# Attention and FFN output accumulated feature-major in PSUM, then copied and transposed back through a shared job bank before the residual add

A Trainium2 kernel in raw Bass, reviewed for correctness before it was run.

## The reference

~~~python
import numpy as np
import jax
import jax.numpy as jnp
def _softmax(x, axis=-1):
    return jax.nn.softmax(x, axis=axis)
def _gelu(x):
    return jax.nn.gelu(x, approximate=True)
def _silu(x):
    return jax.nn.silu(x)
def _sigmoid(x):
    return jax.nn.sigmoid(x)
def _layernorm(x, axis=-1, eps=1e-05):
    m = jnp.mean(x, axis=axis, keepdims=True)
    v = jnp.var(x, axis=axis, keepdims=True)
    return (x - m) / jnp.sqrt(v + eps)
def _scatter_add(tgt, idx, src, axis=0):
    return tgt.at[idx].add(src)
def _segment_sum(src, seg, n):
    return jax.ops.segment_sum(src, seg, n)
kernel_name = 'mk_prb_d1_jaxref_r8_894094'
def setup_inputs(seed: int=0):
    np.random.seed(seed)
    _w = jnp.asarray
    def _L0_attn_setup():
        import jax, jax.numpy as jnp
        import numpy as np
        B, S, E, H, Dh = (2, 256, 128, 16, 64)
        key = jax.random.key(seed)
        ks = jax.random.split(key, 8)
        w = 0.02
        return {'x': jax.random.normal(ks[0], (B, S, E), jnp.float32), 'Wq': jax.random.normal(ks[1], (H, Dh, E), jnp.float32) * w, 'bq': jax.random.normal(ks[2], (H, Dh), jnp.float32) * w, 'Wk': jax.random.normal(ks[3], (H, Dh, E), jnp.float32) * w, 'bk': jax.random.normal(ks[4], (H, Dh), jnp.float32) * w, 'Wv': jax.random.normal(ks[5], (H, Dh, E), jnp.float32) * w, 'bv': jax.random.normal(ks[6], (H, Dh), jnp.float32) * w, 'proj': jax.random.normal(ks[7], (H * Dh, E), jnp.float32) * w}
    _L0_attn_in = _L0_attn_setup()
    def _L0_ffn_setup():
        import jax, jax.numpy as jnp
        import numpy as np
        B, C, D, O = (4, 512, 128, 128)
        PROJ = 32
        RANKS = [1, 2, 4, 8]
        E = len(RANKS)
        CLAMP_MAX = float(np.log(1.0 / 0.01))
        def _l2norm(v, axis):
            return v / jnp.maximum(jnp.linalg.norm(v, axis=axis, keepdims=True), 1e-12)
        key = jax.random.key(seed)
        ks = jax.random.split(key, 16)
        inp = {'x': jax.random.normal(ks[0], (B, C, D), dtype=jnp.float32), 'W': jax.random.normal(ks[1], (O, D), dtype=jnp.float32) / np.sqrt(D), 'Wp': jax.random.normal(ks[2], (PROJ, D), dtype=jnp.float32) / np.sqrt(D), 'bp': jnp.zeros((PROJ,), dtype=jnp.float32), 'sim': jax.random.normal(ks[3], (PROJ, E), dtype=jnp.float32) * 0.01, 'temp': jnp.full((1,), np.log(1.0 / 0.5), dtype=jnp.float32)}
        for i, r in enumerate(RANKS):
            inp[f'Wd{i}'] = jax.random.normal(ks[4 + 2 * i], (r, D), dtype=jnp.float32) / r
            inp[f'Wu{i}'] = jax.random.normal(ks[5 + 2 * i], (O, r), dtype=jnp.float32) * 0.01
        return inp
    _L0_ffn_in = _L0_ffn_setup()
    _d = {'L0_attn_x': _L0_attn_in['x'], 'L0_attn_Wq': _L0_attn_in['Wq'], 'L0_attn_bq': _L0_attn_in['bq'], 'L0_attn_Wk': _L0_attn_in['Wk'], 'L0_attn_bk': _L0_attn_in['bk'], 'L0_attn_Wv': _L0_attn_in['Wv'], 'L0_attn_bv': _L0_attn_in['bv'], 'L0_attn_proj': _L0_attn_in['proj'], 'L0_ffn_W': _L0_ffn_in['W'], 'L0_ffn_Wp': _L0_ffn_in['Wp'], 'L0_ffn_bp': _L0_ffn_in['bp'], 'L0_ffn_sim': _L0_ffn_in['sim'], 'L0_ffn_temp': _L0_ffn_in['temp'], 'L0_ffn_Wd0': _L0_ffn_in['Wd0'], 'L0_ffn_Wu0': _L0_ffn_in['Wu0'], 'L0_ffn_Wd1': _L0_ffn_in['Wd1'], 'L0_ffn_Wu1': _L0_ffn_in['Wu1'], 'L0_ffn_Wd2': _L0_ffn_in['Wd2'], 'L0_ffn_Wu2': _L0_ffn_in['Wu2'], 'L0_ffn_Wd3': _L0_ffn_in['Wd3'], 'L0_ffn_Wu3': _L0_ffn_in['Wu3']}
    _x0 = _d['L0_attn_x']
    _d['L0_attn_x'] = jax.random.normal(jax.random.fold_in(jax.random.key(seed), 1), (16, 512, 128), dtype=_x0.dtype)
    del _x0
    return _d
def reference(L0_attn_x, L0_attn_Wq, L0_attn_bq, L0_attn_Wk, L0_attn_bk, L0_attn_Wv, L0_attn_bv, L0_attn_proj, L0_ffn_W, L0_ffn_Wp, L0_ffn_bp, L0_ffn_sim, L0_ffn_temp, L0_ffn_Wd0, L0_ffn_Wu0, L0_ffn_Wd1, L0_ffn_Wu1, L0_ffn_Wd2, L0_ffn_Wu2, L0_ffn_Wd3, L0_ffn_Wu3):
    def _L0_attn_ref(x, Wq, bq, Wk, bk, Wv, bv, proj):
        import jax, jax.numpy as jnp
        import numpy as np
        B, S, E, H, Dh = (2, 256, 128, 16, 64)
        b, s, e = x.shape
        h, dh, _ = Wq.shape
        scale = jnp.sqrt(jnp.asarray(dh, x.dtype))
        q = jnp.einsum('bse,hde->bhsd', x, Wq) + bq[None, :, None, :]
        k = jnp.einsum('bse,hde->bhsd', x, Wk) + bk[None, :, None, :]
        v = jnp.einsum('bse,hde->bhsd', x, Wv) + bv[None, :, None, :]
        causal = jnp.triu(jnp.ones((s, s), bool), 1)
        scores = jnp.einsum('bhsd,bhtd->bhst', q, k) / scale
        scores = jnp.where(causal[None, None], -jnp.inf, scores)
        att = jax.nn.softmax(scores, axis=-1) / scale
        z = jnp.einsum('bhst,bhtd->bhsd', att, v)
        z = z.reshape(b, s, h * dh)
        return z @ proj
    def _L0_ffn_ref(x, W, Wp, bp, sim, temp, Wd0, Wu0, Wd1, Wu1, Wd2, Wu2, Wd3, Wu3):
        import jax, jax.numpy as jnp
        import numpy as np
        B, C, D, O = (4, 512, 128, 128)
        PROJ = 32
        RANKS = [1, 2, 4, 8]
        E = len(RANKS)
        CLAMP_MAX = float(np.log(1.0 / 0.01))
        def _l2norm(v, axis):
            return v / jnp.maximum(jnp.linalg.norm(v, axis=axis, keepdims=True), 1e-12)
        base = jnp.einsum('bcd,od->bco', x, W)
        xf = x.reshape(-1, x.shape[-1])
        proj = _l2norm(xf @ Wp.T + bp, axis=1)
        simn = _l2norm(sim, axis=0)
        scale = jnp.exp(jnp.minimum(temp, CLAMP_MAX))
        logits = proj @ simn * scale
        lw = jax.nn.softmax(logits, axis=1)
        top1 = jnp.argmax(lw, axis=1)
        ret = jnp.where(jnp.arange(E)[None, :] == top1[:, None], lw, 0.0)
        ret = ret.reshape(x.shape[0], x.shape[1], E)
        downs = (Wd0, Wd1, Wd2, Wd3)
        ups = (Wu0, Wu1, Wu2, Wu3)
        l = jnp.stack([jnp.einsum('bcr,or->bco', jnp.einsum('bcd,rd->bcr', x, d), u) for d, u in zip(downs, ups)], axis=2)
        res = jnp.sum(ret[..., None] * l, axis=2)
        return base + res
    x = L0_attn_x
    xn = _layernorm(x, axis=-1)
    x = x + _L0_attn_ref(xn, L0_attn_Wq, L0_attn_bq, L0_attn_Wk, L0_attn_bk, L0_attn_Wv, L0_attn_bv, L0_attn_proj) + _L0_ffn_ref(xn, L0_ffn_W, L0_ffn_Wp, L0_ffn_bp, L0_ffn_sim, L0_ffn_temp, L0_ffn_Wd0, L0_ffn_Wu0, L0_ffn_Wd1, L0_ffn_Wu1, L0_ffn_Wd2, L0_ffn_Wu2, L0_ffn_Wd3, L0_ffn_Wu3)
    return x
_drawn_inputs = setup_inputs
def setup_inputs(seed=0):
    import zlib
    import numpy as np
    out = dict(_drawn_inputs(seed))
    spreads = {'L0_ffn_bp': (0.0, 0.8)}
    factors = {'L0_attn_Wq': 8.0,
     'L0_attn_bq': 8.0,
     'L0_attn_Wk': 8.0,
     'L0_attn_bk': 8.0,
     'L0_attn_Wv': 8.0,
     'L0_attn_bv': 8.0,
     'L0_attn_proj': 8.0,
     'L0_ffn_Wp': 3.079,
     'L0_ffn_sim': 2.981,
     'L0_ffn_Wd0': 3.469,
     'L0_ffn_Wu0': 3.253,
     'L0_ffn_Wd1': 5.642,
     'L0_ffn_Wu1': 5.608,
     'L0_ffn_Wd2': 7.971,
     'L0_ffn_Wu2': 7.913,
     'L0_ffn_Wd3': 8.0,
     'L0_ffn_Wu3': 8.0}
    for name, (base, spread) in spreads.items():
        noise = np.random.default_rng([zlib.crc32(name.encode()), seed]).standard_normal(out[name].shape)
        drawn = base * np.exp(spread * noise) if base else spread * noise
        out[name] = jnp.asarray(drawn.astype(out[name].dtype))
    for name, factor in factors.items():
        out[name] = (out[name] * factor).astype(out[name].dtype)
    return out
~~~

## The kernel before

This version passed the check below.

~~~python
from contextlib import ExitStack
import concourse.bass as bass
from concourse import mybir
F32 = mybir.dt.float32
F32R = mybir.dt.float32r
ALU = mybir.AluOpType
ACT = mybir.ActivationFunctionType
AX_X = mybir.AxisListType.X
P = 128
NBATCH, S, E = 16, 512, 128
H, DH = 16, 64
NPAIR = H // 2
NBLK = S // P
RANKS = (1, 2, 4, 8)
NEXP = len(RANKS)
RSUM = sum(RANKS)
PROJ = 32
NRD = PROJ + RSUM
RPAD = 48
LN_EPS = 1e-5
CLAMP_MAX = 4.605170185988092
L2_EPS = 1e-12
INV_SCALE = 1.0 / DH ** 0.5
MASKED = -1e30
HUGE = 3e38
UNITS = NPAIR * NBLK
QUAD = 4
NQUAD = H // QUAD
ROWS = S // H
LAG_T = 3
LAG_PV = (8, 10)
LAG_Z = (9, 11)
LAG_OUT = 15
NROT = 4
JOBS = {}
LEAD = {"k": NBLK, "q": NBLK + 1}
for _p in range(NPAIR):
    for _kind in LEAD:
        JOBS[(NBLK * _p - LEAD[_kind]) % UNITS] = (_kind, _p)
JOBS[6] = ("router", 0)
JOBS[25] = ("xt", 0)
JOBS[26] = ("gated", 0)
V_STEPS = (29, 30, 1, 5, 9, 13, 17, 21)
for _n, _s in enumerate(V_STEPS):
    JOBS[_s] = ("v", _n)
AHEAD = (25, 27, 28, 29, 30, 31)
KEY_STEPS = sorted(_s for _s in JOBS if JOBS[_s][0] == "k")
HI_KINDS = ("q", "k", "xt")
STEP_ROUTER, STEP_GATED = 6, 26
STEP_FINAL, STEP_BASE, STEP_LORA = 12, 13, 29
STEP_STATS, STEP_NORM = 17, 22
R_CHAIN = 19
R_FIRST = 2 * (STEP_ROUTER + 2)
def bank_of(s):
    return s % 2
def count_jobs(s, kinds=None):
    jobs = [j for j in JOBS if bank_of(j) == bank_of(s) and (kinds is None or JOBS[j][0] in kinds)]
    return len([j for j in jobs if j in AHEAD]) + len([j for j in jobs if j <= s]), len(jobs)
class Counts:
    def __init__(self, eng, b):
        self.eng, self.b, self.base = eng, b, {}
    def at(self, per_batch, k):
        if isinstance(self.b, int):
            return self.b * per_batch + k
        if per_batch not in self.base:
            self.base[per_batch] = self.eng.snap(self.b * per_batch)
        return self.base[per_batch] + k if k else self.base[per_batch]
    def fixed(self, value):
        if not isinstance(value, int):
            self.eng.compute_val(value)
        return value
    def head(self, s, h):
        return self.at(2 * UNITS, 2 * s + h + 1)
    def unit(self, s):
        return self.at(UNITS, s + 1)
    def values(self, p, h):
        return self.at(H, 2 * p + h + 1)
    def quad(self, g):
        return self.at(NQUAD, g + 1)
    def job(self, s, back=0):
        n, per_batch = count_jobs(s)
        return self.at(per_batch, n - back * per_batch)
    def hi(self, s, back=0):
        n, per_batch = count_jobs(s, HI_KINDS)
        return self.at(per_batch, n - back * per_batch)
def due(s, lag, every, first, tail):
    n, rest = divmod(s - lag, every)
    return None if rest or (first and n < 0) or (tail and n >= 0) else n
def wait(eng, semaphore, value):
    if not isinstance(value, int) or value > 0:
        eng.wait_ge(semaphore, value)
def own(h):
    return slice(DH * h, DH * h + DH)
def other(h):
    return own(1 - h)
def width(s):
    return P * (s % NBLK + 1)
def build(nc, x, Wq, bq, Wk, bk, Wv, bv, proj, W, Wp, bp, sim, temp, Wd, Wu, out):
    with ExitStack() as ctx:
        def sb(name, shape, dt=F32):
            return ctx.enter_context(nc.sbuf_tensor(name, shape, dt))
        def psum(name):
            return ctx.enter_context(nc.psum_tensor(name, [P, S], F32))
        def sem(name):
            return ctx.enter_context(nc.semaphore(name))
        scores = [psum(f"scores{h}") for h in range(2)]
        ptp = [psum(f"ptp{h}") for h in range(2)]
        zp = psum("zp")
        outp = psum("outp")
        jobp = [psum(f"jobp{n}") for n in range(2)]
        weight_banks = [*scores, *ptp, zp, outp]
        w_in = [sb(f"w_in{n}", [P, NPAIR, E]) for n in range(3)]
        w_hi = [sb(f"w_hi{n}", [P, H * DH], F32R) for n in range(3)]
        w_lo = [sb(f"w_lo{n}", [P, H * DH], F32R) for n in range(3)]
        projs = sb("projs", [P, NPAIR, E])
        small_in = sb("small_in", [P, 4, P])
        wt = sb("wt", [P, E])
        wrd = sb("wrd", [P, NRD])
        wut = sb("wut", [RSUM, E])
        bqk = sb("bqk", [P, 2 * NPAIR])
        bv_b = sb("bv_b", [P, H * DH])
        bv8 = sb("bv8", [P, H * DH])
        bp_b = sb("bp_b", [P, PROJ])
        sim_b = sb("sim_b", [P, PROJ, NEXP])
        sim_sq = sb("sim_sq", [P, PROJ, NEXP])
        sim_unit = sb("sim_unit", [P, NEXP, PROJ])
        simn = sb("simn", [P, NEXP, PROJ])
        sim_norm = sb("sim_norm", [P, 4, NEXP])
        temp_b = sb("temp_b", [P, 1])
        temp_c = sb("temp_c", [P, 1])
        gate_scale = sb("gate_scale", [P, 1])
        ident = sb("ident", [P, P])
        mask = sb("mask", [P, S])
        power = sb("power", [P, 2, NBLK])
        xin = sb("xin", [P, NBLK, E])
        stats = sb("stats", [P, NBLK, 6])
        meanvar = sb("meanvar", [P, NBLK, 2])
        eps = sb("eps", [P, NBLK])
        var_eps = sb("var_eps", [P, NBLK])
        rstd = sb("rstd", [P, NBLK])
        xn = sb("xn", [P, NBLK, E])
        xt = sb("xt", [P, S])
        xt_hi = sb("xt_hi", [P, S], F32R)
        xt_lo = sb("xt_lo", [P, S], F32R)
        xres = sb("xres", [P, NBLK, E])
        osb = sb("osb", [P, NBLK, E])
        q_parts = sb("q_parts", [P, 2, 2, S], F32R)
        k_twice = sb("k_twice", [P, 2, 2, S], F32R)
        k_lo = sb("k_lo", [P, 2, S], F32R)
        v_sb = sb("v_sb", [P, NBLK, H * DH])
        sm = sb("sm", [P, 2, 2, S])
        nmax = sb("nmax", [P, NROT, 2])
        den = sb("den", [P, NROT, 2])
        rden = sb("rden", [P, NROT, 2])
        prob = sb("prob", [P, NROT, 2, S])
        pt = sb("pt", [P, 2, 2, NBLK, S])
        zs = sb("zs", [P, 2, QUAD, NPAIR, ROWS])
        u = sb("u", [P, NBLK, PROJ])
        dn = sb("dn", [P, NBLK, RSUM])
        usq = sb("usq", [P, NBLK, PROJ])
        unorm = sb("unorm", [P, 4, NBLK])
        uprod = sb("uprod", [P, NBLK, NEXP, PROJ])
        lg = sb("lg", [P, 7, NBLK, NEXP])
        row = sb("row", [P, 5, NBLK])
        gated = sb("gated", [P, NBLK, RSUM])
        gated_t = sb("gated_t", [RSUM, S])
        w_loaded = [sem(f"w_loaded{n}") for n in range(3)]
        small_loaded = sem("small_loaded")
        xin_loaded = sem("xin_loaded")
        xres_loaded = sem("xres_loaded")
        out_stored = sem("out_stored")
        zeroed = sem("zeroed")
        k_copied = sem("k_copied")
        consts_ready = sem("consts_ready")
        wbank_ready = sem("wbank_ready")
        w_hi_ready = sem("w_hi_ready")
        w_lo_ready = sem("w_lo_ready")
        small_bank_ready = sem("small_bank_ready")
        small_ready = sem("small_ready")
        setup_chain = sem("setup_chain")
        simsq_ready = sem("simsq_ready")
        simnorm_ready = sem("simnorm_ready")
        temp_ready = sem("temp_ready")
        gate_scale_ready = sem("gate_scale_ready")
        ln_chain = sem("ln_chain")
        var_ready = sem("var_ready")
        rstd_ready = sem("rstd_ready")
        xn_ready = sem("xn_ready")
        s_ready = sem("s_ready")
        sm_ready = sem("sm_ready")
        p_ready = sem("p_ready")
        r_ready = sem("r_ready")
        pn_ready = sem("pn_ready")
        t_ready = sem("t_ready")
        pt_ready = [sem(f"pt_ready{h}") for h in range(2)]
        pv_ready = sem("pv_ready")
        z_ready = sem("z_ready")
        o_ready = sem("o_ready")
        final_ready = sem("final_ready")
        job_ready = [sem(f"job_ready{n}") for n in range(2)]
        job_hi = [sem(f"job_hi{n}") for n in range(2)]
        job_done = [sem(f"job_done{n}") for n in range(2)]
        unorm_ready = sem("unorm_ready")
        unorm_root = sem("unorm_root")
        lg_ready = sem("lg_ready")
        lg_exp = sem("lg_exp")
        gated_ready = sem("gated_ready")
        r_chain = sem("r_chain")
        block = ctx.enter_context(nc.Block())
        n_small = 2 + 2 * NEXP + 7
        @block.sync
        def _(sp):
            def tok(t):
                return t.rearrange("(n p) e -> p n e", p=P)
            sp.dma_start(xin[:], tok(x[0])).then_inc(xin_loaded, 16)
            for n, w in enumerate((Wq, Wk, Wv)):
                sp.dma_start(w_in[n][:], w.rearrange("(c a) d e -> (a d) c e", a=2)).then_inc(w_loaded[n], 16)
            sp.dma_start(small_in[:, 0, :], W).then_inc(small_loaded, 16)
            sp.dma_start(small_in[0:PROJ, 1, :], Wp).then_inc(small_loaded, 16)
            r0 = 0
            for n, r in enumerate(RANKS):
                sp.dma_start(small_in[PROJ + r0:PROJ + r0 + r, 1, :], Wd[n]).then_inc(small_loaded, 16)
                sp.dma_start(small_in[:, 2, r0:r0 + r], Wu[n]).then_inc(small_loaded, 16)
                r0 += r
            for n, t in enumerate((bq, bk)):
                sp.dma_start(small_in[NPAIR * n:NPAIR * (n + 1), 3, :],
                             t.rearrange("(c a) d -> c (a d)", a=2)).then_inc(small_loaded, 16)
            sp.dma_start(bv_b[:], bv.rearrange("h d -> (h d)").partition_broadcast(P)).then_inc(small_loaded, 16)
            sp.dma_start(bp_b[:], bp.partition_broadcast(P)).then_inc(small_loaded, 16)
            sp.dma_start(sim_b[:].rearrange("p a b -> p (a b)"),
                         sim.rearrange("a b -> (a b)").partition_broadcast(P)).then_inc(small_loaded, 16)
            sp.dma_start(temp_b[:], temp.partition_broadcast(P)).then_inc(small_loaded, 16)
            sp.dma_start(projs[:], proj.rearrange("(c p) e -> p c e", p=P)).then_inc(small_loaded, 16)
            def rows(t, b):
                if isinstance(b, int):
                    return tok(t[b])
                return t[bass.ds(b, 1), :, :].rearrange("o (n p) e -> p (o n) e", p=P)
            def copy_keys(c, s):
                n = JOBS[s][1]
                sp.wait_ge(job_hi[bank_of(s)], c.hi(s))
                for h in range(2):
                    sp.dma_start(k_twice[other(h), h, n % 2, :].bitcast(F32),
                                 k_twice[own(h), h, n % 2, :].bitcast(F32)).then_inc(k_copied, 16)
            def batch(b):
                c = Counts(sp, b)
                first, last = b == 0 if isinstance(b, int) else False, b is last_batch
                if not last:
                    sp.wait_ge(xn_ready, c.at(1, 1))
                    sp.dma_start(xin[:], rows(x, b + 1)).then_inc(xin_loaded, 16)
                for s in KEY_STEPS:
                    if s < STEP_FINAL:
                        copy_keys(c, s)
                if not first:
                    sp.wait_ge(final_ready, c.at(1, 0))
                    sp.dma_start(rows(out, b - 1), osb[:]).then_inc(out_stored, 16)
                    sp.wait_ge(out_stored, c.at(16, 0))
                sp.dma_start(xres[:], rows(x, b)).then_inc(xres_loaded, 16)
                for s in KEY_STEPS:
                    if s >= STEP_FINAL and not (last and s in AHEAD):
                        copy_keys(c, s)
            last_batch = NBATCH - 1
            copy_keys(Counts(sp, -1), KEY_STEPS[-1])
            batch(0)
            with sp.Fori(1, last_batch) as b:
                batch(b)
            batch(last_batch)
            sp.wait_ge(final_ready, NBATCH)
            sp.dma_start(tok(out[last_batch]), osb[:]).then_inc(out_stored, 16)
            sp.wait_ge(out_stored, 16 * NBATCH)
        @block.gpsimd
        def _(pool):
            nc.gpsimd.memset(ident[:], 0.0).then_inc(zeroed, 1)
            nc.gpsimd.memset(mask[:], 0.0).then_inc(zeroed, 1)
            nc.gpsimd.memset(power[:, 0, :], -0.5).then_inc(zeroed, 1)
            nc.gpsimd.memset(power[:, 1, :], 0.5).then_inc(zeroed, 1)
            pool.wait_ge(zeroed, 4)
            nc.gpsimd.affine_select(out=ident[:], in_=ident[:], compare_op=ALU.not_equal, fill=1.0,
                                    base=0, pattern=[[-1, P]], channel_multiplier=1).then_inc(consts_ready, 1)
            for odd in range(2):
                pool.wait_ge(consts_ready, 1 + odd)
                diagonal = mask[64 * odd:64 * odd + 64, S - P:S]
                nc.gpsimd.affine_select(out=diagonal, in_=diagonal, compare_op=ALU.is_ge, fill=MASKED,
                                        base=odd, pattern=[[-1, P]], channel_multiplier=2).then_inc(consts_ready, 1)
            def root(c):
                pool.wait_ge(var_ready, c.at(1, 2))
                nc.gpsimd.tensor_tensor(rstd[:], var_eps[:], power[:, 0, :], ALU.pow).then_inc(rstd_ready, 1)
            pool.wait_ge(consts_ready, 3)
            root(Counts(pool, -1))
            pool.wait_ge(simsq_ready, 1)
            nc.gpsimd.tensor_tensor(sim_norm[:, 1, :], sim_norm[:, 0, :], power[:, 1, 0:NEXP], ALU.pow)\
                .then_inc(simnorm_ready, 1)
            def normalise(c, s):
                pool.wait_ge(r_ready, c.unit(s))
                for h in range(2):
                    part = prob[:, s % NROT, h, 0:width(s)]
                    scale = rden[:, s % NROT, h:h + 1].to_broadcast([P, width(s)])
                    nc.gpsimd.tensor_tensor(part, part, scale, ALU.mult).then_inc(pn_ready, 1)
            def batch(b, last):
                c = Counts(pool, b)
                for s in range(UNITS):
                    if s == STEP_ROUTER + 4:
                        pool.wait_ge(unorm_ready, c.at(1, 1))
                        nc.gpsimd.tensor_tensor(unorm[:, 1, :], unorm[:, 0, :], power[:, 1, :], ALU.pow)\
                            .then_inc(unorm_root, 1)
                    if s == STEP_STATS + 3 and not last:
                        root(c)
                    normalise(c, s)
            batch(0, False)
            with pool.Fori(1, NBATCH - 1) as b:
                batch(b, False)
            batch(NBATCH - 1, True)
        @block.scalar
        def _(act):
            for n, bank in enumerate(weight_banks):
                act.wait_ge(wbank_ready, n + 1)
                nc.scalar.activation(w_hi[n // 2][:, S * (n % 2):S * (n % 2) + S], bank[:], ACT.Copy)\
                    .then_inc(w_hi_ready, 1)
            act.wait_ge(temp_ready, 1)
            nc.scalar.activation(gate_scale[:], temp_c[:], ACT.Exp).then_inc(gate_scale_ready, 1)
            def job(c, s, back=0):
                kind, n = JOBS[s]
                bank = bank_of(s)
                if kind not in HI_KINDS:
                    return
                act.wait_ge(job_ready[bank], c.job(s, back))
                if kind == "xt":
                    nc.scalar.activation(xt_hi[:], jobp[bank][:], ACT.Copy)
                    nc.scalar.activation(xt[:], jobp[bank][:], ACT.Copy).then_inc(job_hi[bank], 1)
                else:
                    dst, col = (q_parts, n) if kind == "q" else (k_twice, NPAIR + n)
                    for h in range(2):
                        done = nc.scalar.activation(dst[own(h), h, n % 2, :], jobp[bank][own(h), :], ACT.Identity,
                                                    bias=bqk[own(h), col:col + 1])
                    done.then_inc(job_hi[bank], 1)
            def evacuate_z(c, p, h):
                act.wait_ge(pv_ready, c.values(p, h))
                if p % 2 == 0 and h == 0:
                    wait(act, o_ready, c.quad(p // 2 - 2))
                src = zp[:, S // 2 * h:S // 2 * (h + 1)].rearrange("p (r c) -> p c r", c=NPAIR)
                nc.scalar.activation(zs[:, p // 2 % 2, 2 * (p % 2) + h, :, :], src, ACT.Copy).then_inc(z_ready, 1)
            def exponentials(c, s):
                for h in range(2):
                    act.wait_ge(sm_ready, c.head(s, h))
                    wait(act, t_ready, c.head(s - NROT, h))
                    nc.scalar.activation(prob[:, s % NROT, h, 0:width(s)], sm[:, s % 2, h, 0:width(s)], ACT.Exp,
                                         bias=nmax[:, s % NROT, h:h + 1], scale=-1.0,
                                         accum_out=den[:, s % NROT, h:h + 1]).then_inc(p_ready, 1)
            def evacuate_pt(c, s):
                act.wait_ge(t_ready, c.head(s, 0))
                i, p = s % NBLK, s // NBLK
                if i == 0:
                    wait(act, pv_ready, c.values(p - 2, 0))
                src = ptp[0][:, 0:width(s)].rearrange("p (j q) -> p j q", q=P)
                nc.scalar.activation(pt[:, p % 2, 0, 0:i + 1, P * i:P * i + P], src, ACT.Copy)\
                    .then_inc(pt_ready[0], 1)
            act.wait_ge(small_ready, 4)
            for s in AHEAD:
                job(Counts(act, -1), s)
            def step(c, s, first=False, last=False, tail=False):
                for h in range(2):
                    p = due(s, LAG_Z[h], NBLK, first, tail)
                    if p is not None:
                        evacuate_z(c, p, h)
                if not tail:
                    if s - 1 in JOBS and not (last and s - 1 in AHEAD):
                        job(c, s - 1)
                    if s == 0 and not first:
                        job(c, UNITS - 1, back=1)
                    if s == STEP_ROUTER + 8:
                        act.wait_ge(lg_ready, c.at(1, 1))
                        nc.scalar.activation(lg[:, 3, :, :], lg[:, 2, :, :], ACT.Exp).then_inc(lg_exp, 1)
                unit = due(s, LAG_T, 1, first, tail)
                if unit is not None:
                    evacuate_pt(c, unit)
                if not tail:
                    exponentials(c, s)
            def batch(b, first, last):
                c = Counts(act, b)
                for s in range(UNITS):
                    step(c, s, first, last)
            batch(0, True, False)
            with act.Fori(1, NBATCH - 1) as b:
                batch(b, False, False)
            batch(NBATCH - 1, False, True)
            c = Counts(act, NBATCH)
            for s in range(STEP_FINAL):
                step(c, s, tail=True)
        @block.vector
        def _(dve):
            def statistics(c, part):
                if part == 0:
                    dve.wait_ge(xin_loaded, c.at(16, 32))
                    for n in range(NBLK):
                        last = nc.vector.bn_stats(stats[:, n, :], xin[:, n, :])
                    last.then_inc(ln_chain, 1)
                if part == 1:
                    dve.wait_ge(ln_chain, c.at(2, 3))
                    nc.vector.memset(eps[:], LN_EPS)
                    for n in range(NBLK):
                        last = nc.vector.bn_aggr(meanvar[:, n, :], stats[:, n, :])
                    last.then_inc(ln_chain, 1)
                if part == 2:
                    dve.wait_ge(ln_chain, c.at(2, 4))
                    nc.vector.tensor_tensor(var_eps[:], meanvar[:, :, 1], eps[:], ALU.add).then_inc(var_ready, 1)
            def layernorm(c, half):
                dve.wait_ge(rstd_ready, c.at(1, 2))
                for n in range(2 * half, 2 * half + 2):
                    done = nc.vector.tensor_scalar(xn[:, n, :], xin[:, n, :], meanvar[:, n, 0:1], rstd[:, n:n + 1],
                                                   ALU.subtract, ALU.mult)
                if half == 1:
                    done.then_inc(xn_ready, 1)
            def job(c, s, back=0):
                kind, n = JOBS[s]
                bank = bank_of(s)
                src = jobp[bank]
                if kind in HI_KINDS:
                    dve.wait_ge(job_hi[bank], c.hi(s, back))
                else:
                    dve.wait_ge(job_ready[bank], c.job(s, back))
                if kind in ("q", "k"):
                    hi, col = (q_parts, n) if kind == "q" else (k_twice, NPAIR + n)
                    for h in range(2):
                        lo = q_parts[other(h), h, n % 2, :] if kind == "q" else k_lo[own(h), n % 2, :]
                        done = nc.vector.scalar_tensor_tensor(
                            out=lo, in0=src[own(h), :], scalar=bqk[own(h), col:col + 1],
                            in1=hi[own(h), h, n % 2, :].bitcast(F32), op0=ALU.add, op1=ALU.subtract)
                elif kind == "xt":
                    done = nc.vector.tensor_tensor(xt_lo[:], src[:], xt_hi[:].bitcast(F32), ALU.subtract)
                elif kind == "v":
                    cols = slice(S * (n // NBLK), S * (n // NBLK) + S)
                    done = nc.vector.scalar_tensor_tensor(
                        out=v_sb[:, n % NBLK, cols], in0=src[:], scalar=INV_SCALE, in1=bv8[:, cols],
                        op0=ALU.mult, op1=ALU.add)
                elif kind == "router":
                    rd = src[:, 0:NBLK * RPAD].rearrange("p (n r) -> p n r", r=RPAD)
                    nc.vector.tensor_tensor(u[:], rd[:, :, 0:PROJ],
                                            bp_b[:].unsqueeze(1).to_broadcast([P, NBLK, PROJ]), ALU.add)
                    done = nc.vector.tensor_copy(dn[:], rd[:, :, PROJ:NRD])
                else:
                    done = nc.vector.tensor_copy(gated_t[:], src[0:RSUM, :])
                done.then_inc(job_done[bank], 1)
            before = Counts(dve, -1)
            for part in range(3):
                statistics(before, part)
            for half in range(2):
                layernorm(before, half)
            links = [0]
            def link(ins):
                links[0] += 1
                ins.then_inc(setup_chain, 1)
                dve.wait_ge(setup_chain, links[0])
            for n, bank in enumerate(weight_banks):
                dve.wait_ge(w_hi_ready, n + 1)
                cols = slice(S * (n % 2), S * (n % 2) + S)
                nc.vector.tensor_tensor(w_lo[n // 2][:, cols], bank[:], w_hi[n // 2][:, cols].bitcast(F32),
                                        ALU.subtract).then_inc(w_lo_ready, 1)
            dve.wait_ge(small_bank_ready, 1)
            small = jobp[1]
            nc.vector.tensor_copy(wt[:], small[:, 0:P]).then_inc(small_ready, 1)
            nc.vector.tensor_copy(wrd[:], small[:, P:P + NRD]).then_inc(small_ready, 1)
            nc.vector.tensor_copy(wut[:], small[0:RSUM, 2 * P:3 * P]).then_inc(small_ready, 1)
            nc.vector.tensor_copy(bqk[:], small[:, 3 * P:3 * P + 2 * NPAIR]).then_inc(small_ready, 1)
            nc.vector.tensor_scalar(temp_c[:], temp_b[:], CLAMP_MAX, None, ALU.min).then_inc(temp_ready, 1)
            nc.vector.tensor_scalar(bv8[:], bv_b[:], INV_SCALE, None, ALU.mult)
            link(nc.vector.tensor_tensor(sim_sq[:], sim_b[:], sim_b[:], ALU.mult))
            nc.vector.tensor_reduce(sim_norm[:, 0, :], sim_sq[:].rearrange("p a b -> p b a"), AX_X, ALU.add)\
                .then_inc(simsq_ready, 1)
            dve.wait_ge(simnorm_ready, 1)
            link(nc.vector.tensor_scalar(sim_norm[:, 2, :], sim_norm[:, 1, :], L2_EPS, None, ALU.max))
            link(nc.vector.reciprocal(sim_norm[:, 3, :], sim_norm[:, 2, :]))
            link(nc.vector.tensor_tensor(sim_unit[:], sim_b[:].rearrange("p a b -> p b a"),
                                         sim_norm[:, 3, :].unsqueeze(2).to_broadcast([P, NEXP, PROJ]), ALU.mult))
            dve.wait_ge(gate_scale_ready, 1)
            link(nc.vector.tensor_scalar(simn[:], sim_unit[:], gate_scale[:, 0:1], None, ALU.mult))
            for s in AHEAD:
                job(before, s)
            def reciprocals(c, s):
                dve.wait_ge(p_ready, c.head(s, 1))
                nc.vector.reciprocal(rden[:, s % NROT, :], den[:, s % NROT, :]).then_inc(r_ready, 1)
            def maximum(c, s):
                cols = width(s)
                for h in range(2):
                    scored, read = c.fixed(c.head(s, h)), c.fixed(c.head(s - 2, h))
                    dve.wait_ge(consts_ready, 3)
                    dve.wait_ge(s_ready, scored)
                    wait(dve, p_ready, read)
                    nc.vector.tensor_tensor_reduce(
                        out=sm[:, s % 2, h, 0:cols], in0=scores[h][:, 0:cols], in1=mask[:, S - cols:S],
                        scale=-INV_SCALE, scalar=HUGE, op0=ALU.add, op1=ALU.min,
                        accum_out=nmax[:, s % NROT, h:h + 1]).then_inc(sm_ready, 1)
            def evacuate_pt(c, s):
                dve.wait_ge(t_ready, c.head(s, 1))
                i, p = s % NBLK, s // NBLK
                if i == 0:
                    wait(dve, pv_ready, c.values(p - 2, 1))
                src = ptp[1][:, 0:width(s)].rearrange("p (j q) -> p j q", q=P)
                nc.vector.tensor_copy(pt[:, p % 2, 1, 0:i + 1, P * i:P * i + P], src).then_inc(pt_ready[1], 1)
            def final(c):
                dve.wait_ge(o_ready, c.at(NQUAD, 0))
                dve.wait_ge(xres_loaded, c.at(16, 0))
                nc.vector.tensor_tensor(osb[:].rearrange("p n e -> p (n e)"), outp[:],
                                        xres[:].rearrange("p n e -> p (n e)"), ALU.add).then_inc(final_ready, 1)
            def router(c, t):
                def prior(n):
                    dve.wait_ge(r_chain, c.at(R_CHAIN, n))
                def over_experts(m):
                    return m.unsqueeze(2).to_broadcast([P, NBLK, NEXP])
                t -= R_FIRST
                logits, shifted, exps, weights, chosen, routed = (lg[:, n, :, :] for n in (1, 2, 3, 4, 5, 6))
                taken = row[:, 4, :]
                if t == 0:
                    dve.wait_ge(job_done[bank_of(STEP_ROUTER)], c.job(STEP_ROUTER))
                    nc.vector.tensor_tensor(usq[:], u[:], u[:], ALU.mult)
                    nc.vector.tensor_tensor(uprod[:], u[:].unsqueeze(2).to_broadcast([P, NBLK, NEXP, PROJ]),
                                            simn[:].unsqueeze(1).to_broadcast([P, NBLK, NEXP, PROJ]), ALU.mult)\
                        .then_inc(r_chain, 1)
                if t == 1:
                    prior(1)
                    nc.vector.tensor_reduce(unorm[:, 0, :], usq[:], AX_X, ALU.add).then_inc(unorm_ready, 1)
                    nc.vector.tensor_reduce(lg[:, 0, :, :], uprod[:], AX_X, ALU.add).then_inc(r_chain, 1)
                if t == 6:
                    dve.wait_ge(unorm_root, c.at(1, 1))
                    nc.vector.tensor_scalar(unorm[:, 2, :], unorm[:, 1, :], L2_EPS, None, ALU.max).then_inc(r_chain, 1)
                if t == 7:
                    prior(3)
                    nc.vector.reciprocal(unorm[:, 3, :], unorm[:, 2, :]).then_inc(r_chain, 1)
                if t == 8:
                    prior(4)
                    nc.vector.tensor_tensor(logits, lg[:, 0, :, :], over_experts(unorm[:, 3, :]), ALU.mult)\
                        .then_inc(r_chain, 1)
                if t == 9:
                    prior(5)
                    nc.vector.tensor_reduce(row[:, 0, :], logits, AX_X, ALU.max).then_inc(r_chain, 1)
                if t == 10:
                    prior(6)
                    nc.vector.tensor_tensor(shifted, logits, over_experts(row[:, 0, :]), ALU.subtract)\
                        .then_inc(lg_ready, 1)
                if t == 15:
                    dve.wait_ge(lg_exp, c.at(1, 1))
                    nc.vector.tensor_reduce(row[:, 1, :], exps, AX_X, ALU.add).then_inc(r_chain, 1)
                if t == 16:
                    prior(7)
                    nc.vector.reciprocal(row[:, 2, :], row[:, 1, :]).then_inc(r_chain, 1)
                if t == 17:
                    prior(8)
                    nc.vector.tensor_tensor(weights, exps, over_experts(row[:, 2, :]), ALU.mult).then_inc(r_chain, 1)
                if t == 18:
                    prior(9)
                    nc.vector.tensor_reduce(row[:, 3, :], weights, AX_X, ALU.max).then_inc(r_chain, 1)
                if t == 19:
                    prior(10)
                    nc.vector.tensor_tensor(chosen, weights, over_experts(row[:, 3, :]), ALU.is_ge)\
                        .then_inc(r_chain, 1)
                if t == 20:
                    prior(11)
                    nc.vector.tensor_copy(taken, lg[:, 5, :, 0]).then_inc(r_chain, 1)
                for e in range(1, NEXP):
                    if t == 19 + 2 * e:
                        prior(10 + 2 * e)
                        nc.vector.tensor_tensor(lg[:, 5, :, e], lg[:, 5, :, e], taken, ALU.is_gt).then_inc(r_chain, 1)
                    if t == 20 + 2 * e:
                        prior(11 + 2 * e)
                        nc.vector.tensor_tensor(taken, taken, lg[:, 5, :, e], ALU.max).then_inc(r_chain, 1)
                if t == 27:
                    prior(18)
                    nc.vector.tensor_tensor(routed, weights, chosen, ALU.mult).then_inc(r_chain, 1)
                if t == 28:
                    prior(19)
                    r0 = 0
                    for e, r in enumerate(RANKS):
                        last = nc.vector.tensor_tensor(gated[:, :, r0:r0 + r], dn[:, :, r0:r0 + r],
                                                       lg[:, 6, :, e:e + 1].to_broadcast([P, NBLK, r]), ALU.mult)
                        r0 += r
                    last.then_inc(gated_ready, 1)
            def step(c, s, first=False, last=False, tail=False):
                unit = due(s, 1, 1, first, tail)
                if unit is not None:
                    reciprocals(c, unit)
                if not tail:
                    maximum(c, s)
                    router(c, 2 * s)
                unit = due(s, LAG_T, 1, first, tail)
                if unit is not None:
                    evacuate_pt(c, unit)
                if s == STEP_FINAL and not first:
                    final(c)
                if tail:
                    return
                if s > 0 and s - 1 in JOBS and not (last and s - 1 in AHEAD):
                    job(c, s - 1)
                if s == 0 and not first:
                    job(c, UNITS - 1, back=1)
                if s - STEP_STATS in range(3) and not last:
                    statistics(c, s - STEP_STATS)
                if s - STEP_NORM in range(2) and not last:
                    layernorm(c, s - STEP_NORM)
                router(c, 2 * s + 1)
            def batch(b, first, last):
                c = Counts(dve, b)
                for s in range(UNITS):
                    step(c, s, first, last)
            batch(0, True, False)
            with dve.Fori(1, NBATCH - 1) as b:
                batch(b, False, False)
            batch(NBATCH - 1, False, True)
            c = Counts(dve, NBATCH)
            for s in range(STEP_FINAL + 1):
                step(c, s, tail=True)
        @block.tensor
        def _(pe):
            def job(c, s):
                kind, n = JOBS[s]
                bank = bank_of(s)
                dst = jobp[bank]
                wait(pe, job_done[bank], c.job(s) - 1)
                if kind in ("q", "k"):
                    w = 0 if kind == "q" else 1
                    cols = slice(P * n, P * n + P)
                    for a, m in ((w_hi, xt_hi), (w_hi, xt_lo), (w_lo, xt_hi)):
                        tokens = m[:].rearrange("p (i q t) -> p i t q", q=P // 2, t=2) if kind == "q" else m[:]
                        done = nc.tensor.matmul(dst[:], a[w][:, cols], tokens, start=a is w_hi and m is xt_hi,
                                                stop=a is w_lo)
                elif kind == "v":
                    cols, keys = slice(S * (n // NBLK), S * (n // NBLK) + S), slice(P * (n % NBLK), P * (n % NBLK) + P)
                    for a, m in ((xt_hi, w_hi), (xt_hi, w_lo), (xt_lo, w_hi)):
                        done = nc.tensor.matmul(dst[:], a[:, keys], m[2][:, cols], start=a is xt_hi and m is w_hi,
                                                stop=a is xt_lo)
                elif kind == "xt":
                    pe.wait_ge(xn_ready, c.at(1, 2))
                    for i in range(NBLK):
                        done = nc.tensor.transpose(dst[:, P * i:P * i + P], xn[:, i, :], ident[:])
                elif kind == "router":
                    for i in range(NBLK):
                        done = nc.tensor.matmul(dst[:, RPAD * i:RPAD * i + NRD], xt[:, P * i:P * i + P], wrd[:],
                                                start=True, stop=True)
                else:
                    pe.wait_ge(gated_ready, c.at(1, 1))
                    for i in range(NBLK):
                        done = nc.tensor.transpose(dst[0:RSUM, P * i:P * i + P], gated[:, i, :], ident[:])
                done.then_inc(job_ready[bank], 1)
            pe.wait_ge(consts_ready, 1)
            for n, bank in enumerate(weight_banks):
                pe.wait_ge(w_loaded[n // 2], 16)
                for j in range(4):
                    last = nc.tensor.transpose(bank[:, P * j:P * j + P], w_in[n // 2][:, 4 * (n % 2) + j, :], ident[:])
                last.then_inc(wbank_ready, 1)
            pe.wait_ge(small_loaded, 16 * n_small)
            small = jobp[1]
            nc.tensor.transpose(small[:, 0:P], small_in[:, 0, :], ident[:])
            nc.tensor.transpose(small[:, P:P + NRD], small_in[0:NRD, 1, :], ident[0:NRD, 0:NRD])
            nc.tensor.transpose(small[0:RSUM, 2 * P:3 * P], small_in[:, 2, 0:RSUM], ident[:])
            nc.tensor.transpose(small[:, 3 * P:3 * P + 2 * NPAIR], small_in[0:2 * NPAIR, 3, :],
                                ident[0:2 * NPAIR, 0:2 * NPAIR]).then_inc(small_bank_ready, 1)
            pe.wait_ge(w_lo_ready, len(weight_banks))
            pe.wait_ge(small_ready, 4)
            for s in AHEAD:
                job(Counts(pe, -1), s)
            def score(c, s):
                i, p = s % NBLK, s // NBLK
                if i == 0:
                    for ahead in LEAD.values():
                        js = (s - ahead) % UNITS
                        pe.wait_ge(job_done[bank_of(js)], c.job(js, back=int(s < ahead)))
                    pe.wait_ge(k_copied, c.at(32 * NPAIR, 32 * (p + 1)))
                queries = slice(P * i, P * i + P)
                for h in range(2):
                    wait(pe, sm_ready, c.head(s - 1, h))
                    nc.tensor.matmul(scores[h][:, 0:width(s)], q_parts[:, h, p % 2, queries],
                                     k_twice[:, h, p % 2, 0:width(s)], start=True, stop=False)
                for h in range(2):
                    nc.tensor.matmul(scores[h][:, 0:width(s)], q_parts[own(h), h, p % 2, queries],
                                     k_lo[own(h), p % 2, 0:width(s)], start=False, stop=True).then_inc(s_ready, 1)
            def transpose(c, s):
                for h in range(2):
                    pe.wait_ge(pn_ready, c.head(s, h))
                    wait(pe, pt_ready[h], c.unit(s - 1))
                    for j in range(s % NBLK + 1):
                        done = nc.tensor.transpose(ptp[h][:, P * j:P * j + P], prob[:, s % NROT, h, P * j:P * j + P],
                                                   ident[:])
                    done.then_inc(t_ready, 1)
            def values(c, p, h):
                pe.wait_ge(pt_ready[h], c.unit(NBLK * p + NBLK - 1))
                wait(pe, z_ready, c.values(p, h) - 1)
                if h == 0 and p in (0, NPAIR // 2):
                    for bank in range(2):
                        made = [js for js in V_STEPS[:4] if js not in AHEAD] if p == 0 else V_STEPS[4:]
                        made = [js for js in made if bank_of(js) == bank]
                        if made:
                            pe.wait_ge(job_done[bank], c.job(max(made)))
                col = DH * (2 * (p % NPAIR) + h)
                z0 = S // 2 * h
                for j in range(NBLK):
                    for odd in range(2):
                        seen = pt[:, p % 2, h, j, :].rearrange("p (i t q) -> p i t q", t=2, q=P // 2)[:, j:, odd, :]
                        done = nc.tensor.matmul(zp[DH * odd:DH * odd + DH, z0 + P // 2 * j:z0 + S // 2],
                                                v_sb[:, j, col:col + DH], seen, start=j == 0, stop=j == NBLK - 1)
                done.then_inc(pv_ready, 1)
            def project(c, g, half):
                pe.wait_ge(z_ready, c.values(2 * g + 1, 1))
                for n in range(NPAIR // 2 * half, NPAIR // 2 * (half + 1)):
                    for h in range(QUAD):
                        done = nc.tensor.matmul(outp[ROWS * h:ROWS * h + ROWS, P * (g % NQUAD):P * (g % NQUAD) + P],
                                                zs[:, g % 2, h, n, :], projs[:, n, :],
                                                start=False, stop=False, skip_group_check=True)
                if half == 1:
                    done.then_inc(o_ready, 1)
            def base(c):
                wait(pe, final_ready, c.at(1, 0))
                for i in range(NBLK):
                    cols = slice(P * i, P * i + P)
                    nc.tensor.matmul(outp[:, cols], xt[:, cols], wt[:], start=i == 0, stop=False,
                                     skip_group_check=True)
            def lora(c):
                pe.wait_ge(job_done[bank_of(STEP_GATED)], c.job(STEP_GATED))
                for i in range(NBLK):
                    cols = slice(P * i, P * i + P)
                    nc.tensor.matmul(outp[:, cols], gated_t[:, cols], wut[:], start=False, stop=False,
                                     skip_group_check=True)
            def step(c, s, first=False, last=False, tail=False):
                if not tail:
                    score(c, s)
                unit = due(s, LAG_T, 1, first, tail)
                if unit is not None:
                    transpose(c, unit)
                for h in range(2):
                    p = due(s, LAG_PV[h], NBLK, first, tail)
                    if p is not None:
                        values(c, p, h)
                n = due(s, LAG_OUT, NBLK, first, tail)
                if n is not None:
                    project(c, n // 2, n % 2)
                if tail:
                    return
                if s == STEP_BASE:
                    base(c)
                if s == STEP_LORA:
                    lora(c)
                if s in JOBS and not (last and s in AHEAD):
                    job(c, s)
            def batch(b, first, last):
                c = Counts(pe, b)
                for s in range(UNITS):
                    step(c, s, first, last)
            batch(0, True, False)
            with pe.Fori(1, NBATCH - 1) as b:
                batch(b, False, False)
            batch(NBATCH - 1, False, True)
            c = Counts(pe, NBATCH)
            for s in range(STEP_FINAL):
                step(c, s, tail=True)
_INS = ["x", "Wq", "bq", "Wk", "bk", "Wv", "bv", "proj"]
_FFN = ["W", "Wp", "bp", "sim", "temp"]
_NAMES = ([f"L0_attn_{n}" for n in _INS] + [f"L0_ffn_{n}" for n in _FFN]
          + [f"L0_ffn_Wd{n}" for n in range(NEXP)] + [f"L0_ffn_Wu{n}" for n in range(NEXP)])
def kernel(**inputs):
    import numpy as _np
    import concourse.bacc as _bacc
    from concourse import mybir as _mybir
    from concourse.bass_utils import run_bass_kernel_spmd as _run
    nc = _bacc.Bacc("TRN2", target_bir_lowering=False, num_devices=1)
    arrays, args = {}, []
    for name in _NAMES:
        a = _np.ascontiguousarray(inputs[name])
        arrays[f"in_{name}_dram"] = a
        args.append(nc.dram_tensor(f"in_{name}_dram", a.shape, _mybir.dt.from_np(a.dtype), kind="ExternalInput").ap())
    out = nc.dram_tensor("out_0_dram", (NBATCH, S, E), F32, kind="ExternalOutput").ap()
    build(nc, *args[:13], args[13:17], args[17:21], out)
    r = _run(nc, [arrays], core_ids=[0])
    return r.results[0]["out_0_dram"]
~~~

## The change

The output accumulator `outp` now holds features on partitions and tokens along the free axis, so `base` and `lora` become one 512-column matmul each and `project` becomes one full-array matmul per weight chunk instead of four 32-row ones. Once a batch's sum is complete, ScalarE copies it to `y_t`. TensorE transposes it back to token-major in the job bank that is idle around step 14, and VectorE adds the residual from there at step 15. Three new semaphore hand-offs (`y_copied`, `y_ready`, and `final_ready` ahead of job 16) tie the stages together.

~~~diff
--- before.py
+++ after.py
@@ -46,9 +46,9 @@
 AHEAD = (25, 27, 28, 29, 30, 31)
 KEY_STEPS = sorted(_s for _s in JOBS if JOBS[_s][0] == "k")
 HI_KINDS = ("q", "k", "xt")
 STEP_ROUTER, STEP_GATED = 6, 26
-STEP_FINAL, STEP_BASE, STEP_LORA = 12, 13, 29
+STEP_EVAC, STEP_BASE, STEP_OUT, STEP_FINAL, STEP_LORA = 12, 13, 14, 15, 29
 STEP_STATS, STEP_NORM = 17, 22
 R_CHAIN = 19
 R_FIRST = 2 * (STEP_ROUTER + 2)
 def bank_of(s):
@@ -153,9 +153,10 @@
         den = sb("den", [P, NROT, 2])
         rden = sb("rden", [P, NROT, 2])
         prob = sb("prob", [P, NROT, 2, S])
         pt = sb("pt", [P, 2, 2, NBLK, S])
-        zs = sb("zs", [P, 2, QUAD, NPAIR, ROWS])
+        zs = sb("zs", [P, 2, NPAIR, QUAD, ROWS])
+        y_t = sb("y_t", [P, S])
         u = sb("u", [P, NBLK, PROJ])
         dn = sb("dn", [P, NBLK, RSUM])
         usq = sb("usq", [P, NBLK, PROJ])
         unorm = sb("unorm", [P, 4, NBLK])
@@ -195,8 +196,10 @@
         pt_ready = [sem(f"pt_ready{h}") for h in range(2)]
         pv_ready = sem("pv_ready")
         z_ready = sem("z_ready")
         o_ready = sem("o_ready")
+        y_copied = sem("y_copied")
+        y_ready = sem("y_ready")
         final_ready = sem("final_ready")
         job_ready = [sem(f"job_ready{n}") for n in range(2)]
         job_hi = [sem(f"job_hi{n}") for n in range(2)]
         job_done = [sem(f"job_done{n}") for n in range(2)]
@@ -336,9 +339,12 @@
                 act.wait_ge(pv_ready, c.values(p, h))
                 if p % 2 == 0 and h == 0:
                     wait(act, o_ready, c.quad(p // 2 - 2))
                 src = zp[:, S // 2 * h:S // 2 * (h + 1)].rearrange("p (r c) -> p c r", c=NPAIR)
-                nc.scalar.activation(zs[:, p // 2 % 2, 2 * (p % 2) + h, :, :], src, ACT.Copy).then_inc(z_ready, 1)
+                nc.scalar.activation(zs[:, p // 2 % 2, :, 2 * (p % 2) + h, :], src, ACT.Copy).then_inc(z_ready, 1)
+            def evacuate_sum(c):
+                act.wait_ge(o_ready, c.at(NQUAD, 0))
+                nc.scalar.activation(y_t[:], outp[:], ACT.Copy).then_inc(y_copied, 1)
             def exponentials(c, s):
                 for h in range(2):
                     act.wait_ge(sm_ready, c.head(s, h))
                     wait(act, t_ready, c.head(s - NROT, h))
@@ -373,8 +379,10 @@
                 if unit is not None:
                     evacuate_pt(c, unit)
                 if not tail:
                     exponentials(c, s)
+                if s == STEP_EVAC and not first:
+                    evacuate_sum(c)
             def batch(b, first, last):
                 c = Counts(act, b)
                 for s in range(UNITS):
                     step(c, s, first, last)
@@ -382,9 +390,9 @@
             with act.Fori(1, NBATCH - 1) as b:
                 batch(b, False, False)
             batch(NBATCH - 1, False, True)
             c = Counts(act, NBATCH)
-            for s in range(STEP_FINAL):
+            for s in range(STEP_EVAC + 1):
                 step(c, s, tail=True)
         @block.vector
         def _(dve):
             def statistics(c, part):
@@ -495,11 +503,11 @@
                     wait(dve, pv_ready, c.values(p - 2, 1))
                 src = ptp[1][:, 0:width(s)].rearrange("p (j q) -> p j q", q=P)
                 nc.vector.tensor_copy(pt[:, p % 2, 1, 0:i + 1, P * i:P * i + P], src).then_inc(pt_ready[1], 1)
             def final(c):
-                dve.wait_ge(o_ready, c.at(NQUAD, 0))
+                dve.wait_ge(y_ready, c.at(1, 0))
                 dve.wait_ge(xres_loaded, c.at(16, 0))
-                nc.vector.tensor_tensor(osb[:].rearrange("p n e -> p (n e)"), outp[:],
+                nc.vector.tensor_tensor(osb[:].rearrange("p n e -> p (n e)"), jobp[bank_of(STEP_OUT)][:],
                                         xres[:].rearrange("p n e -> p (n e)"), ALU.add).then_inc(final_ready, 1)
             def router(c, t):
                 def prior(n):
                     dve.wait_ge(r_chain, c.at(R_CHAIN, n))
@@ -611,8 +619,10 @@
             def job(c, s):
                 kind, n = JOBS[s]
                 bank = bank_of(s)
                 dst = jobp[bank]
+                if s == STEP_OUT + 2:
+                    wait(pe, final_ready, c.at(1, 0))
                 wait(pe, job_done[bank], c.job(s) - 1)
                 if kind in ("q", "k"):
                     w = 0 if kind == "q" else 1
                     cols = slice(P * n, P * n + P)
@@ -697,26 +707,27 @@
                 done.then_inc(pv_ready, 1)
             def project(c, g, half):
                 pe.wait_ge(z_ready, c.values(2 * g + 1, 1))
                 for n in range(NPAIR // 2 * half, NPAIR // 2 * (half + 1)):
-                    for h in range(QUAD):
-                        done = nc.tensor.matmul(outp[ROWS * h:ROWS * h + ROWS, P * (g % NQUAD):P * (g % NQUAD) + P],
-                                                zs[:, g % 2, h, n, :], projs[:, n, :],
-                                                start=False, stop=False, skip_group_check=True)
+                    done = nc.tensor.matmul(outp[:, P * (g % NQUAD):P * (g % NQUAD) + P], projs[:, n, :],
+                                            zs[:, g % 2, n, :, :], start=False, stop=False, skip_group_check=True)
                 if half == 1:
                     done.then_inc(o_ready, 1)
             def base(c):
-                wait(pe, final_ready, c.at(1, 0))
+                wait(pe, y_copied, c.at(1, 0))
+                nc.tensor.matmul(outp[:], wt[:], xt[:], start=True, stop=False, skip_group_check=True)
+            def lora(c):
+                pe.wait_ge(job_done[bank_of(STEP_GATED)], c.job(STEP_GATED))
+                nc.tensor.matmul(outp[:], wut[:], gated_t[:], start=False, stop=False, skip_group_check=True)
+            def transpose_sum(c, tail):
+                bank = bank_of(STEP_OUT)
+                if not tail:
+                    pe.wait_ge(job_done[bank], c.job(STEP_OUT))
+                pe.wait_ge(y_copied, c.at(1, 0))
                 for i in range(NBLK):
                     cols = slice(P * i, P * i + P)
-                    nc.tensor.matmul(outp[:, cols], xt[:, cols], wt[:], start=i == 0, stop=False,
-                                     skip_group_check=True)
-            def lora(c):
-                pe.wait_ge(job_done[bank_of(STEP_GATED)], c.job(STEP_GATED))
-                for i in range(NBLK):
-                    cols = slice(P * i, P * i + P)
-                    nc.tensor.matmul(outp[:, cols], gated_t[:, cols], wut[:], start=False, stop=False,
-                                     skip_group_check=True)
+                    done = nc.tensor.transpose(jobp[bank][:, cols], y_t[:, cols], ident[:])
+                done.then_inc(y_ready, 1)
             def step(c, s, first=False, last=False, tail=False):
                 if not tail:
                     score(c, s)
                 unit = due(s, LAG_T, 1, first, tail)
@@ -728,8 +739,10 @@
                         values(c, p, h)
                 n = due(s, LAG_OUT, NBLK, first, tail)
                 if n is not None:
                     project(c, n // 2, n % 2)
+                if s == STEP_OUT and not first:
+                    transpose_sum(c, tail)
                 if tail:
                     return
                 if s == STEP_BASE:
                     base(c)
@@ -745,9 +758,9 @@
             with pe.Fori(1, NBATCH - 1) as b:
                 batch(b, False, False)
             batch(NBATCH - 1, False, True)
             c = Counts(pe, NBATCH)
-            for s in range(STEP_FINAL):
+            for s in range(STEP_OUT + 1):
                 step(c, s, tail=True)
 _INS = ["x", "Wq", "bq", "Wk", "bk", "Wv", "bv", "proj"]
 _FFN = ["W", "Wp", "bp", "sim", "temp"]
 _NAMES = ([f"L0_attn_{n}" for n in _INS] + [f"L0_ffn_{n}" for n in _FFN]
~~~

## The check

The check is the build for the chip, then a run in the instruction-level simulator with its race detector on. The run must end, and the outputs must be finite and agree with the reference within bounds. The ways it can end:

A. it passes
B. a data race: two accesses to the same memory (SBUF, PSUM or DRAM) that nothing orders, a PSUM bank conflict among them
C. a semaphore race: a wait that different increments can meet, or an increment or clear that is not ordered with a wait and can change what the wait sees
D. deadlock or hang: instructions wait on each other for ever, whether the build finds the cycle, the simulator stops, or the run times out
E. NaN or inf turns up in an output or on the way
F. wrong values: finite, but they differ from the reference by more than the check allows
G. a read of memory that was never written or still holds another tile's data, or an access out of bounds
H. the build refuses the kernel: no space, an operand or instruction that the hardware rules do not allow, or a check of the builder such as low-precision accumulation
I. the chip stops the program with an error

## The review, before the run

**Borrowed job bank (highest risk).** `transpose_sum` writes `jobp[0]`, since `bank_of(14)` is 0. The even job steps are 0, 4, 6, 8, 12, 16, 20, 24, 26, 28 and 30, so the neighbours are jobs 12 and 16.
- Before the write, PE waits `job_done[bank]` at `c.job(STEP_OUT)`. That is 11b + 7: two ahead jobs (28, 30) plus five jobs up to step 14. This is exactly job 12's completion.
- Job 12 is a key job. VectorE waits `job_hi` before its own read, so ScalarE's read of the bank is covered as well.
- After the write, `final` waits `y_ready` at b.
- The next writer is job 16, which waits `final_ready` at b through `if s == STEP_OUT + 2`.
- The borrowed use increments neither `job_ready` nor `job_done`, so `count_jobs` stays valid.
- The tail skips the `job_done` wait. The last bank-0 job of batch 15 is 26, and `lora` at step 29 already waited for it on PE.

**`outp`.** `evacuate_sum` waits `o_ready` at 4b. The fourth increment for batch b-1 comes from the half-1 project at step 11 (n = -1, g = -1). `base` at step 13 waits `y_copied` at b before restarting the bank. In batch 0 the wait is integer 0 and is skipped; the weight-setup use of that bank was closed by `w_lo_ready`. One `start=True` matmul covers all 128 × 512 elements, so every later `start=False` matmul adds onto written data.

**`y_t`.** ScalarE writes it and PE reads it after `y_copied`. The next write waits for the next batch's `o_ready`, which PE raises after those transposes. The Trainium skill's TensorE page states that matmuls complete in program order, so this closes the reuse.

**Counts.** `y_copied`, `y_ready` and `final_ready` each rise once in batches 1 to 15 and once in the tail, giving 16. Tail ranges are 13 steps on ScalarE, 15 on PE and 16 on VectorE, so each includes its last action. The added tail steps do no other work: `due` gives n ≥ 0 or a remainder.

**Deadlock.** The chain is PE 11 → ScalarE 12 → PE 13 (`base`). Then VectorE 13 (job 12) → PE 14 → VectorE 15 → PE 16 (job 16).
- VectorE 13 needs only PE work through step 13, and ScalarE 13 needs values from PE 12.
- VectorE 15 needs score 15, the transposes of unit 12 at PE 15, and an `xres` load issued in the previous batch. None of these needs PE 16.
- Raising `STEP_FINAL` to 15 moves `copy_keys` for step 12 ahead of the SP wait on `final_ready`. It needs only ScalarE 13, and score 16 receives its keys.

**`xres` and `osb`.** The `xres` reload still follows `final_ready` and the completed output store. VectorE's `xres_loaded` wait still covers reuse of `osb`.

**Layout.**
- `zs[:, p // 2 % 2, :, 2 * (p % 2) + h, :]` is [128, 8, 32], matching the `p c r` source.
- `zs[:, g % 2, n, :, :]` flattens to 32·h + r, so the output column is 128g + 32h + r. That is the token index after the head-major reshape.
- `xt` and `gated_t` columns use the same 128·i + p token order.
- Transposing each 128-column block restores [token, feature], matching `xres` viewed as `p (n e)`.
- A multi-dimensional moving operand against a flat output was already used by the q jobs.

**Build limits.** A 512-column fp32 output is one bank, and the Trainium skill's TensorE page allows 512 moving columns for every dtype. SBUF comes to about 183 KB per partition with the extra 2 KiB. `final` has one PSUM operand. The loop values use bases already snapped on PE, ScalarE and VectorE.

**Numerics.** The ScalarE copy and the PE transpose stay fp32. Routing is untouched, and only the arrangement of the fp32 accumulation changes.

The place deserving least trust is the `jobp[0]` hand-off at steps 12 to 16, tail included. The waits above close it.

Chances: A 93%, B 2%, C 0.5%, D 1.5%, E 0.3%, F 1.5%, G 0.3%, H 0.7%, I 0.2%.

Forecast: A

## The result

The version passed the check.

## Which parts matter

Each of these was run through the same check:

- the change without its part at lines 499 to 615 (from `dve.wait_ge(o_ready, c.at(NQUAD, 0))`) of the kernel before: failed with a data race ("PsumBankConflict: PSUM bank conflict (core 0): DVE READ(outp) and the earlier PE WRITE(outp) both use PSUM bank 5, partitions 0-31, and nothing orders them: the earlier instruction is PE instruction #785 and engine DVE is only synchronized with PE instructions through #781. Two engines may not access one 2048-byte PSUM bank within the same 32-partition quadrant at the same time, reads included and whether or not their bytes overlap (here partitions 0-127 on PE and 0-127 on DVE): the bank is one single-ported RAM per partition and the hardware does not ar")

## Why

**The old accumulator must not be read at step 15.** This is the hand-off the runs decide.
- `evacuate_sum` waits `act.wait_ge(o_ready, c.at(NQUAD, 0))` and copies `outp` to `y_t`. `base` waits `wait(pe, y_copied, c.at(1, 0))` before it restarts the bank at step 13.
- `final`, at step 15, therefore has to read the transposed copy: `jobp[bank_of(STEP_OUT)][:]` behind `dve.wait_ge(y_ready, c.at(1, 0))`.
- With that part left out, `final` kept `o_ready` and `outp` at step 15, and the check reported `DVE READ(outp)` against `PE WRITE(outp)`.

**The reported numbers fit one place.** Count PE matmuls and transposes from 1, leaving waits out.
- Setup gives 28 and the ahead jobs 19, so 47.
- Batch 0 gives 128 score, 142 transpose, 96 value, 20 project, 2 base and lora, and 84 job instructions, so 472. The total is 519.
- Batch 1, through the transposes of unit 12 at step 15, gives 64 score, 80 transpose, 64 value, 12 project, 4 sum-transpose, 1 base and 37 job instructions, so 262. The total is 781.

That is the instruction VectorE last synchronised with, through `dve.wait_ge(t_ready, c.head(s, 1))` in `evacuate_pt`. The next four are `project` for quad 0, half 0, and #785 is its last matmul. `base` of the new batch had already restarted the bank, so the read would also have been too late for the right sum. No run shows that, because the race stopped the variant first.

**The borrowed job bank.** `transpose_sum` writes `jobp[0]`.
- Before it, `pe.wait_ge(job_done[bank], c.job(STEP_OUT))` asks for 11b + 7, which is job 12 done. VectorE's part of that job waits `job_hi`, so ScalarE's read is over too.
- After it, job 16 waits `wait(pe, final_ready, c.at(1, 0))`.
- Job 16's own wait, `c.job(s) - 1`, is also 11b + 7. It is already met when the sum enters the bank, so it could not hold job 16 back from the read in `final`. Dropping only the `final_ready` wait should expose that read: not run. The left-out part spans lines 499 to 615, so that variant lacked this wait too, but its message concerns `outp`, so it gives no separate verdict on this wait.

**The tail.** PE skips the `job_done` wait there. The last bank-0 job of batch 15 is job 26, and `lora` already waited for it. The three ranges end at `STEP_EVAC + 1`, `STEP_OUT + 1` and the unchanged `STEP_FINAL + 1`. A PE range left at `STEP_FINAL` would still cover step 14, since `STEP_FINAL` is now 15; a ScalarE range ending at 12 would omit the last `y_copied` and leave PE waiting: not run.

**Layout.** `zs` is now `[P, 2, NPAIR, QUAD, ROWS]`, so the moving operand `zs[:, g % 2, n, :, :]` runs over 32·h + r. That is the same token order the four 32-row outputs gave before. The old write index `zs[:, p // 2 % 2, 2 * (p % 2) + h, :, :]` on the new shape would name 4 × 32 elements per partition against a source of 8 × 32, so the write had to change with the shape: not run. The passing run supports the order used.

**Accumulation start.** One `start=True` matmul over the full `outp` replaces four, of which only the first had `start`. Every later contribution adds onto columns it has written.

The evidence does not settle whether each new wait is needed singly, nor whether the change is faster.

## On a chip

No chip run is shown, so speed and the exact rounding of the fp32 matmuls and transposes on silicon stay open. By the Trainium skill's PSUM page, a starting matmul clears the written bits of its whole bank in every quadrant it writes; by the code, the `base` matmul covers all 128 partitions and 512 columns, so nothing shown suggests that the accumulation would differ there.

## The review in hindsight

The forecast was right. The review marked the borrowed bank as the highest risk and followed it in both directions: 11b + 7 as job 12's completion before the write, and `final_ready` ahead of job 16 after it, with the note that the borrowed use changes neither `job_ready` nor `job_done`.

The `outp` paragraph names `base` as the writer to be held back and stops there, which is enough for the new kernel, because the batch's later TensorE writes to `outp` follow `base` in program order. The run with `final` left on `outp` met its conflict with the step-15 `project` instead, because by then VectorE was already ordered after `base` through later PE work. The review's conclusion does not depend on this, since the new `final` never touches `outp`.

## What to carry to other kernels

When a consumer is moved later in a pipeline, list again every write that the producer can now issue to the old buffer before the read has ended, not only the nearest one; in the failing variant here the reported conflict was with a write after the restart. When a buffer is lent to a second use outside its counted hand-off, check that the next regular user has a wait of its own on the borrower's reader, because its usual count may already be met. In PSUM the unit to order between two engines is the bank and quadrant, reads included, whatever bytes are touched.
